# Filler matmuls on the tensor engine through the attention tail, the router's threshold search and the first expert's gather

A Trainium2 kernel in raw Bass, reviewed for correctness before it was run.

## The reference

~~~python
import numpy as np
import jax
import jax.numpy as jnp
def _softmax(x, axis=-1):
    return jax.nn.softmax(x, axis=axis)
def _gelu(x):
    return jax.nn.gelu(x, approximate=True)
def _silu(x):
    return jax.nn.silu(x)
def _sigmoid(x):
    return jax.nn.sigmoid(x)
def _layernorm(x, axis=-1, eps=1e-05):
    m = jnp.mean(x, axis=axis, keepdims=True)
    v = jnp.var(x, axis=axis, keepdims=True)
    return (x - m) / jnp.sqrt(v + eps)
def _scatter_add(tgt, idx, src, axis=0):
    return tgt.at[idx].add(src)
def _segment_sum(src, seg, n):
    return jax.ops.segment_sum(src, seg, n)
kernel_name = 'mk_flamingo_gated_d1_seqx_r4_610644'
def setup_inputs(seed: int=0):
    np.random.seed(seed)
    _w = jnp.asarray
    def _rec_inputs():
        import jax
        import jax.numpy as jnp
        _rk = jax.random.key(seed)
        x = 7.22e-05 + 1 * jax.random.normal(jax.random.fold_in(_rk, 1), (1, 2048, 256), jnp.float32)
        _lenS = 2048 - jax.random.randint(jax.random.fold_in(_rk, 7), (1,), 0, max(1, 2048 // 4) + 1, jnp.int32)
        _lenS2 = 1601 - jax.random.randint(jax.random.fold_in(_rk, 8), (1,), 0, max(1, 1601 // 4) + 1, jnp.int32)
        _ctx_1024P = jax.random.normal(jax.random.fold_in(_rk, 11), (1, 16, 256), jnp.float32)
        _ctx_1024c = jax.random.dirichlet(jax.random.fold_in(_rk, 511), 0.3 * jnp.ones((16,), jnp.float32), (1, 1601))
        _ctx_1024t = jnp.einsum('bsk,bkd->bsd', _ctx_1024c, _ctx_1024P)
        _ctx_1024t = _ctx_1024t * jax.lax.rsqrt(jnp.mean(jnp.square(_ctx_1024t)) + 1e-12) * 0.953939
        ctx_1024 = 4.13588e-05 + 0.999923 * (_ctx_1024t + 0.3 * jax.random.normal(jax.random.fold_in(_rk, 611), (1, 1601, 256), jnp.float32))
        _g = jax.random.normal(jax.random.fold_in(_rk, 9001), (2, 1), jnp.float32)
        _g = jnp.sign(_g) * jnp.maximum(jnp.abs(_g), 1.0) + (_g == 0) * 1.0
        g_xattn = _g[0]
        g_ffn = _g[1]
        return (x, ctx_1024, g_xattn, g_ffn)
    x, ctx_1024, g_xattn, g_ffn = _rec_inputs()
    def _L0_xattn_setup():
        import jax, jax.numpy as jnp
        import numpy as np
        NUM_HEADS = 8
        D_MODEL = 256
        DIM = D_MODEL // NUM_HEADS
        HEAD_DIM = DIM // NUM_HEADS
        B, S = (4, 512)
        def _split_heads(x):
            b, s, _ = x.shape
            return x.reshape(b, s, NUM_HEADS, HEAD_DIM).transpose(0, 2, 1, 3)
        key = jax.random.key(seed)
        ks = jax.random.split(key, 11)
        sd_in = 1.0 / np.sqrt(D_MODEL)
        sd_o = 1.0 / np.sqrt(DIM)
        return {'queries': jax.random.normal(ks[0], (B, S, D_MODEL), jnp.float32), 'keys': jax.random.normal(ks[1], (B, S, D_MODEL), jnp.float32), 'values': jax.random.normal(ks[2], (B, S, D_MODEL), jnp.float32), 'Wq': jax.random.normal(ks[3], (D_MODEL, DIM), jnp.float32) * sd_in, 'bq': jnp.zeros((DIM,), jnp.float32), 'Wk': jax.random.normal(ks[4], (D_MODEL, DIM), jnp.float32) * sd_in, 'bk': jnp.zeros((DIM,), jnp.float32), 'Wv': jax.random.normal(ks[5], (D_MODEL, DIM), jnp.float32) * sd_in, 'bv': jnp.zeros((DIM,), jnp.float32), 'Wo': jax.random.normal(ks[6], (DIM, D_MODEL), jnp.float32) * sd_o, 'bo': jnp.zeros((D_MODEL,), jnp.float32)}
    _L0_xattn_all = _L0_xattn_setup()
    _L0_xattn_in = {k: v for k, v in _L0_xattn_all.items() if k in ('Wq', 'bq', 'Wk', 'bk', 'Wv', 'bv', 'Wo', 'bo')}
    del _L0_xattn_all
    def _L0_ffn_setup():
        import jax, jax.numpy as jnp
        import numpy as np
        B, S, HID, DFF, E, K = (4, 512, 256, 1024, 8, 512)
        key = jax.random.key(seed)
        ks = jax.random.split(key, 4)
        sc_h = 1.0 / np.sqrt(HID)
        sc_f = 1.0 / np.sqrt(DFF)
        return {'x': jax.random.normal(ks[0], (B, S, HID), jnp.float32), 'router_w': jax.random.normal(ks[1], (HID, E), jnp.float32) * sc_h, 'router_b': jnp.zeros((E,), jnp.float32), 'w1': jax.random.normal(ks[2], (E, HID, DFF), jnp.float32) * sc_h, 'b1': jnp.zeros((E, DFF), jnp.float32), 'w2': jax.random.normal(ks[3], (E, DFF, HID), jnp.float32) * sc_f, 'b2': jnp.zeros((E, HID), jnp.float32)}
    _L0_ffn_all = _L0_ffn_setup()
    _L0_ffn_in = {k: v for k, v in _L0_ffn_all.items() if k in ('router_w', 'router_b', 'w1', 'b1', 'w2', 'b2')}
    del _L0_ffn_all
    return {'x': x, 'ctx_1024': ctx_1024, 'g_xattn': g_xattn, 'g_ffn': g_ffn, 'L0_xattn_Wq': _L0_xattn_in['Wq'], 'L0_xattn_bq': _L0_xattn_in['bq'], 'L0_xattn_Wk': _L0_xattn_in['Wk'], 'L0_xattn_bk': _L0_xattn_in['bk'], 'L0_xattn_Wv': _L0_xattn_in['Wv'], 'L0_xattn_bv': _L0_xattn_in['bv'], 'L0_xattn_Wo': _L0_xattn_in['Wo'], 'L0_xattn_bo': _L0_xattn_in['bo'], 'L0_ffn_router_w': _L0_ffn_in['router_w'], 'L0_ffn_router_b': _L0_ffn_in['router_b'], 'L0_ffn_w1': _L0_ffn_in['w1'], 'L0_ffn_b1': _L0_ffn_in['b1'], 'L0_ffn_w2': _L0_ffn_in['w2'], 'L0_ffn_b2': _L0_ffn_in['b2']}
def reference(x, ctx_1024, g_xattn, g_ffn, L0_xattn_Wq, L0_xattn_bq, L0_xattn_Wk, L0_xattn_bk, L0_xattn_Wv, L0_xattn_bv, L0_xattn_Wo, L0_xattn_bo, L0_ffn_router_w, L0_ffn_router_b, L0_ffn_w1, L0_ffn_b1, L0_ffn_w2, L0_ffn_b2):
    import jax
    import jax.numpy as jnp
    def _L0_xattn_ref(queries, keys, values, Wq, bq, Wk, bk, Wv, bv, Wo, bo):
        import jax, jax.numpy as jnp
        import numpy as np
        NUM_HEADS = 8
        D_MODEL = 256
        DIM = D_MODEL // NUM_HEADS
        HEAD_DIM = DIM // NUM_HEADS
        B, S = (4, 512)
        def _split_heads(x):
            b, s, _ = x.shape
            return x.reshape(b, s, NUM_HEADS, HEAD_DIM).transpose(0, 2, 1, 3)
        q = _split_heads(queries @ Wq + bq)
        k = _split_heads(keys @ Wk + bk)
        v = _split_heads(values @ Wv + bv)
        scale = 1.0 / np.sqrt(D_MODEL / NUM_HEADS).astype(np.float32)
        scores = jnp.einsum('bhqd,bhkd->bhqk', q, k) * scale
        attn = jax.nn.softmax(scores, axis=-1)
        o = jnp.einsum('bhqk,bhkd->bhqd', attn, v)
        b, h, s, hd = o.shape
        o = o.transpose(0, 2, 1, 3).reshape(b, s, h * hd)
        return o @ Wo + bo
    def _L0_ffn_ref(x, router_w, router_b, w1, b1, w2, b2):
        import jax, jax.numpy as jnp
        import numpy as np
        B, S, HID, DFF, E, K = (4, 512, 256, 1024, 8, 512)
        b, s, h = x.shape
        xf = x.reshape(-1, h)
        logits = xf @ router_w + router_b
        scores = jax.nn.softmax(logits, axis=-1)
        G, idx = jax.lax.top_k(scores.T, K)
        toks = xf[idx]
        h1 = jax.nn.relu(jnp.einsum('ekh,ehf->ekf', toks, w1) + b1[:, None, :])
        eo = jnp.einsum('ekf,efh->ekh', h1, w2) + b2[:, None, :]
        contrib = (eo * G[..., None]).reshape(-1, h)
        y = jnp.zeros_like(xf).at[idx.reshape(-1)].add(contrib)
        return y.reshape(b, s, h)
    x = x + jnp.tanh(g_xattn[0]) * _L0_xattn_ref(_layernorm(x, axis=-1), ctx_1024, ctx_1024, L0_xattn_Wq, L0_xattn_bq, L0_xattn_Wk, L0_xattn_bk, L0_xattn_Wv, L0_xattn_bv, L0_xattn_Wo, L0_xattn_bo)
    x = x + jnp.tanh(g_ffn[0]) * _L0_ffn_ref(_layernorm(x, axis=-1), L0_ffn_router_w, L0_ffn_router_b, L0_ffn_w1, L0_ffn_b1, L0_ffn_w2, L0_ffn_b2)
    return x
_drawn_inputs = setup_inputs
def setup_inputs(seed=0):
    import zlib
    import numpy as np
    out = dict(_drawn_inputs(seed))
    spreads = {'L0_xattn_bq': (0.0, 0.8),
     'L0_xattn_bk': (0.0, 0.8),
     'L0_xattn_bv': (0.0, 0.1),
     'L0_xattn_bo': (0.0, 0.1),
     'L0_ffn_router_b': (0.0, 0.335),
     'L0_ffn_b1': (0.0, 0.311),
     'L0_ffn_b2': (0.0, 0.1)}
    factors = {}
    for name, (base, spread) in spreads.items():
        noise = np.random.default_rng([zlib.crc32(name.encode()), seed]).standard_normal(out[name].shape)
        drawn = base * np.exp(spread * noise) if base else spread * noise
        out[name] = jnp.asarray(drawn.astype(out[name].dtype))
    for name, factor in factors.items():
        out[name] = (out[name] * factor).astype(out[name].dtype)
    return out
~~~

## The kernel before

This version passed the check below.

Parts that the change does not touch are left out, as marked.

~~~python
from contextlib import ExitStack
import numpy as np
import concourse.bass as bass
from concourse import mybir
F32 = mybir.dt.float32
F32R = mybir.dt.float32r
BF16 = mybir.dt.bfloat16
U16 = mybir.dt.uint16
I32 = mybir.dt.int32
U32 = mybir.dt.uint32
ALU = mybir.AluOpType
ACT = mybir.ActivationFunctionType
AX = mybir.AxisListType
P = 128
S = 2048
D = 256
KEYS = 1601
NH = 8
HD = 4
E = 8
TOPK = 512
FF = 1024
EPS = 1e-5
SCALE = 1.0 / np.sqrt(np.float32(D / NH))
QT = S // P
NC = 4
CT = QT // NC
CW = CT * P
NKT = -(-KEYS // P)
FULLKT = KEYS // P
KREST = KEYS - FULLKT * P
HG = 4
NG = NH // HG
KB = [(0, 512), (512, 512), (1024, 512), (1536, KREST)]
NKB = len(KB) * NG
MAXW = 401
MAXSTEP = 400
QUARTERS = 4
UQ = 2
UW = UQ * P
PARTS = CT // UQ
PER_CHUNK = NG * PARTS
UNITS = NC * PER_CHUNK
TILES = UQ * 2 * QUARTERS
LEAD = 4
PROBS = 6
ROW_V = 28
KROW_M = 24
HALF_BITS = 15
DIGIT = 3
WAYS = 1 << DIGIT
STEPS = HALF_BITS // DIGIT
SPLIT_T = 8
BIG = 4096.0
KD = D // P
NF = FF // P
UP_BANKS = (3, 4, 7)
NT = TOPK // P
PAIRS = NF // 2
LAG = 2
STEPS_F = NF - LAG
DOWN = STEPS_F + NT
C_ID, C_LOW, C_GRP = 0, 128, 256
C_MASK = 384
C_HEAD = 389
C_PT = 391
C_ONE = C_PT + 2 * QT
C_ALL = C_ONE + 128
C_IOTA = C_ALL
C_END = C_IOTA + P
def constants():
# ... lines 72 to 89 left out
    c[:, C_IOTA:] = np.arange(P)[None, :]
    digits = np.arange(1, WAYS)[None, :] << (DIGIT * np.arange(STEPS - 1, -1, -1))[:, None]
    return c, np.ascontiguousarray(np.broadcast_to(digits.astype(np.float32)[None, :, :, None], (P, STEPS, WAYS - 1, E)))
def build(nc, x, ctxt, g_x, g_f, Wq, bq, Wk, bk, Wv, bv, Wo, bo, rw, rb, w1, b1, w2, b2, cf, cdigits, out, x2d):
    x_v = x.rearrange("o (p t) d -> (o p) t d", t=QT)
# ... lines 95 to 101 left out
    with es:
        def sb(name, shape, dt=F32):
            return es.enter_context(nc.sbuf_tensor(name, shape, dt))
        def sem(name):
            return es.enter_context(nc.semaphore(name))
        cst = sb("cst", [P, C_END])
        digits = sb("digits", [P, STEPS, WAYS - 1, E])
        ident = cst[:, C_ID:C_ID + P]
        ident_bf = sb("ident_bf", [P, P], BF16)
        low_bf = sb("low_bf", [P, P], BF16)
        ones_bf = sb("ones_bf", [P, P], BF16)
# ... lines 113 to 126 left out
        def ar(name, shape, dt=F32):
            return arena.enter_context(nc.sbuf_tensor(name, shape, dt))
# ... lines 129 to 167 left out
        with nc.sbuf_tensor("ctx_sb", [P, NKT, D], F32) as ctx_sb, nc.sbuf_tensor("ctxT", [P, KD, KEYS], F32) as ctxT:
            pass
        probs = ar("probs", [P, PROBS, HG, UW])
        x2 = ar("x2", [P, CT, D])
        x2T = ar("x2T", [P, KD, CW])
        onT = ar("onT", [NH * HD, CW])
        arena.close()
        toks = sb("toks", [P, NT, D])
        tokh = sb("tokh", [P, KD, TOPK], F32R)
        tokl = sb("tokl", [P, KD, TOPK], F32R)
        hf = sb("hf", [P, 2, TOPK])
        h1h = sb("h1h", [P, NF, TOPK], F32R)
        h1l = sb("h1l", [P, NF, TOPK], F32R)
        onehot = sb("onehot", [P, P, QT], BF16)
        hit = sb("hit", [P, QT, NT], BF16)
        dat_hit = sb("dat_hit", [P, QT, NT, 5], BF16)
        posi = sb("posi", [P, E * QT], I32)
        pos_tile = sb("pos_tile", [P, E * QT], I32)
        pos_row = sb("pos_row", [P, E * QT], BF16)
        biased = sb("biased", [P, NT, D])
        eo = sb("eo", [P, NT, D])
        rmax = sb("rmax", [P, QT])
        rex = sb("rex", [P, QT, E])
        rsum = sb("rsum", [P, QT])
        score = sb("score", [P, E, QT])
        byt = sb("byt", [P, QT, E])
        bits = sb("bits", [P, 2, QT, E], I32)
        high = sb("high", [P, QT, E], U16)
        rest = sb("rest", [P, 2, QT, E])
        low = sb("low", [P, QT, E], U16)
        ge = sb("ge", [P, WAYS - 1, QT, E], BF16)
        cand = sb("cand", [P, WAYS - 1, E], U16)
        met = sb("met", [P, 2, WAYS, E])
        tops = sb("tops", [P, 2, E])
        gteq = sb("gteq", [P, 2, E * QT], BF16)
        onesw = sb("onesw", [P, 2 * E * QT])
        runs = sb("runs", [P, 2, E, QT])
        offs = sb("offs", [P, 2, E])
        posr = sb("posr", [P, 2, E * QT])
        res = sb("res", [P, E, QT])
        dat = sb("dat", [P, E, QT, 5], BF16)
        gsum = sb("gsum", [P, NT])
        gall = sb("gall", [P, E, NT])
        idx_new = sb("idx_new", [P, NT], U32)
        idx_get = sb("idx_get", [P, NT], U32)
        idx_mid = sb("idx_mid", [P, NT], U32)
        idx_put = sb("idx_put", [P, NT], U32)
        ps = es.enter_context(nc.psum_tensor("ps", [P, 8, 512], F32))
        PV, JOB = 7, 2
        CTX_BANKS = (0, 1, 3, 6)
        job = ps[:, JOB, :]
        s_cst, s_wts, s_gate, s_rwts, s_b1, s_b2 = [sem(n) for n in ("consts_in", "weights_in", "gates_in", "router_in", "b1_in", "b2_in")]
        s_x = [sem(f"x_in{c}") for c in range(NC)]
        s_ctx = [sem(f"ctx_in{c}") for c in range(4)]
        s_zero, s_wrep, s_tg, s_bob, s_bf = [sem(n) for n in ("zeroed", "weights_spread", "tanh_done", "bo_scaled", "consts_cast")]
        s_biasp, s_bias = sem("bias_psum"), sem("bias_ready")
        s_ct, s_ctt, s_ctt1 = sem("ctx_transposed"), sem("ctx_taken_low_half"), sem("ctx_taken_high_half")
        s_kp = sem("k_projected")
        s_v, s_vp = sem("v_transposed"), sem("v_ready")
        s_st1, s_mv1, s_ve1, s_rs1, s_xn = [sem(n) for n in ("ln1_stats", "ln1_mean_var", "ln1_var_eps", "ln1_rstd", "ln1_out")]
        s_st2, s_mv2, s_ve2, s_rs2, s_x2 = [sem(n) for n in ("ln2_stats", "ln2_mean_var", "ln2_var_eps", "ln2_rstd", "ln2_out")]
        s_xb = sem("x_plus_bo")
        s_T, s_Tt, s_Q = sem("xn_transposed"), sem("xn_taken"), sem("q_projected")
        s_xf, s_c1, s_t1, s_c2, s_rows, s_kpad0, s_kpad1 = [sem(n) for n in (
            "qk_biased", "qk_high", "qk_rest", "qk_middle", "qk_rows", "k_padded_group0", "k_padded_group1")]
        s_nm, s_lgr = sem("max_negated"), sem("logits_taken")
        s_mm, s_mr, s_mp, s_mpl, s_qf = [sem(n) for n in ("max_scores", "max_reduced", "max_parts", "max_placed", "q_full")]
        s_sc, s_ex, s_pv, s_o = sem("scores"), sem("probs_ready"), sem("pv_done"), sem("o_taken")
        s_S, s_rec, s_on = sem("o_transposed"), sem("rowsum_inverse"), sem("o_normalised")
        s_N, s_Nt = sem("o_back"), sem("o_back_taken")
        s_wt = sem("wo_scaled")
        s_W, s_x1, s_X, s_Xt, s_R, s_lg = [sem(n) for n in ("wo_done", "x1_ready", "x2_transposed", "x2T_taken", "router_done", "logits")]
        s_out1, s_x2st = sem("x1_stored"), sem("x2_stored")
        s_b1p, s_b1t = sem("b1_transposed"), sem("b1_ready")
        s_dve = sem("vector_chain")
        s_rd, s_re, s_cmp, s_tot, s_gteq, s_rank = [sem(n) for n in (
            "router_shifted", "router_exp", "compared", "expert_counts", "above_and_equal", "ranks")]
        s_iota = sem("iota_spread")
        s_score, s_dat = sem("router_scores"), sem("score_parts")
        s_gat = [sem(f"rows_gathered{t}") for t in range(NT)]
        s_oh, s_sl, s_slt, s_idx, s_idxt = [sem(n) for n in ("onehots", "slots", "slots_taken", "indices", "indices_taken")]
        s_ip, s_im, s_ig = sem("put_indices"), sem("middle_indices"), sem("get_indices")
        s_tr, s_th, s_tl = sem("rows_transposed"), sem("rows_high"), sem("rows_low")
        s_w1in = [sem(f"w1_in_half{h}") for h in range(2)]
        s_w2in = [sem(f"w2_in_half{h}") for h in range(2)]
        s_w1h, s_w1l, s_w2h, s_w2l = [sem(n) for n in ("w1_high", "w1_low", "w2_high", "w2_low")]
        s_hit, s_dh = sem("slot_tiles_hit"), sem("slot_data")
        s_W1, s_hf, s_hh, s_hl = sem("up_done"), sem("h_ready"), sem("h_high"), sem("h_low")
        s_dn, s_bi, s_eo, s_put = sem("down_steps"), sem("b2_added"), sem("expert_out"), sem("rows_added")
        block = es.enter_context(nc.Block())
        def kt_rows(kt):
            return P if kt < FULLKT else KREST
        def at_least(eng, s, n):
            if isinstance(n, int) and n <= 0:
                return
            eng.wait_ge(s, n)
        def apart(eng, s, n):
            at_least(eng, s, n)
            if not isinstance(n, int):
                eng.nop(nofuse=True)
        def unit(u):
            c, r = divmod(u, PER_CHUNK)
# ... lines 270 to 280 left out
        PLACE = 10
        O_THIS, O_LAST, BACK_AT, WO_AT = (2, 4), (0, 4), (0, 7), ((0, 10), (0, 12))
        XN_AT, Q_AT = ((0, 9), (0, 11)), ((1, 3), (1, 6))
        X2_AT, ROUTER_AT = ((2, 6), (2, 8)), ((2, 10), (2, 12))
        LAST = NC - 1
        HALF_O, HALF_BACK, HALF_WO, HALF_B1, HALF_X2, HALF_ROUTER = [(UNITS - 1, k) for k in (2, 3, 5, 8, 10, 12)]
        def part_of(c, half):
            return c if c < LAST else LAST + half
        def o_part(c, g, half):
            return NG * c + g + (half if (c, g) == (LAST, 1) else 0)
        def part_tiles(c, half):
            return range(CT) if c < LAST else range(UQ * half, UQ * half + UQ)
        LN1_AT, LN2_AT = ((0, 0), (0, 1), (0, 2), (0, 3)), ((1, 2), (1, 3), (1, 4), (1, 5))
        FIRST_VALUES, FIRST_KEYS, FIRST_QUERIES = (2, 6, 10, 13), (3, 7), 11
        BLOCKS = [("k", j, 0) for j in range(4)] + [("q", 0, 0)] + [("k", j, 1) for j in range(4)] + [("q", 0, 1)]
        def rows_of(c, g):
            return BLOCKS.index(("q", 0, g)) + 1 if c == 0 else NKB + NG * c + g + 1
        def split_rest(eng, op, n, half, w):
            apart(eng, s_rows, n)
# ... lines 300 to 364 left out
        def _(pool):
# ... lines 366 to 383 left out
            def add_rb(c):
                pool.wait_ge(s_rwts, 64)
                pool.wait_ge(s_lgr, 2 * (c + 1))
                rows = lg[:, CT * c:CT * c + CT, :]
                nc.gpsimd.tensor_tensor(rows, rows, rbb[:, :].unsqueeze(1).to_broadcast([P, CT, E]), ALU.add).then_inc(s_lg, 1)
            def add_bo(c):
                apart(pool, s_xn, c + 1)
                nc.gpsimd.tensor_tensor(xs[:, bass.ts(c, CT), :], xs[:, bass.ts(c, CT), :],
                                        bob[:, :].unsqueeze(1).to_broadcast([P, CT, D]), ALU.add).then_inc(s_xb, 1)
            def add_wo(c):
                pool.wait_ge(s_xb, c + 1)
# ... lines 395 to 507 left out
        def _(act):
            def take(dst, src, s):
                return nc.scalar.activation(dst, src, ACT.Copy).then_inc(s, 1)
            def qk_bias(n, half, kind, g, w, bank, s_ready, cnt_ready):
# ... lines 512 to 520 left out
                nc.scalar.activation(xf[:, half, 0:w], ps[:, bank, 0:w], ACT.Identity, bias=bias).then_inc(s_xf, 1)
            def take_v(j, g, bank=PV):
                tiles, w = (4, P) if j < 3 else (1, KREST)
                if (j, g) == (0, 0):
                    act.wait_ge(s_zero, 4)
# ... lines 526 to 535 left out
            act.wait_ge(s_cst, 16)
            nc.scalar.activation(ident_bf[:, :], ident, ACT.Copy).then_inc(s_bf, 1)
            for j in range(4):
                act.wait_ge(s_ct, KD * j + 1)
# ... lines 540 to 545 left out
                if j == 2:
                    for k in range(KD):
                        act.wait_ge(s_T, k + 1)
                        take(xnT[:, k, :], ps[:, (JOB, PV)[k], :], s_Tt)
                if j >= 2:
                    take_v(j - 2, 0)
            qk_bias(3, 1, "k", 0, KB[3][1], 5, s_kp, 4)
            take_v(2, 0)
            take_v(3, 0)
            qk_bias(4, 0, "q", 0, CW, JOB, s_Q, 1)
            act.wait_ge(s_gate, 48)
            nc.scalar.activation(tg[:, :], gates[:, :], ACT.Tanh).then_inc(s_tg, 1)
# ... lines 558 to 586 left out
            def take_o(u):
                c, g, h, r = unit(u)
                act.wait_ge(s_pv, NKT * (u + 1))
                at_least(act, s_S, NG * (c - 1) + g + 1)
                take(osb[:, g, UW * h:UW * h + UW], ps[:, PV, 0:UW], s_o)
            def q_full(u):
                c, g, h, r = unit(u)
# ... lines 594 to 656 left out
            take_N(LAST, 1, 4)
            take(iota_x[:, :, :], cst[:, C_IOTA:C_IOTA + P].unsqueeze(2).to_broadcast([P, P, QT]), s_iota)
            take_X_half(1, 0)
            act.wait_ge(s_rd, 1)
# ... lines 661 to 685 left out
        def _(dve):
# ... lines 687 to 694 left out
            for w, r in ((wk_sb, wkr), (wq_sb, wqr)):
                for k in range(KD):
                    for g in range(NG):
                        last = nc.vector.tensor_copy(
                            r[:, k, g, :].rearrange("p (h j d) -> p h j d", h=HG, d=HD)[:, :, 0:6, :],
                            w[:, k, 16 * g:16 * g + 16].rearrange("p (h d) -> p h d", d=HD).unsqueeze(2).to_broadcast([P, HG, 6, HD]))
            for g in range(NG):
                for k in range(KD):
# ... lines 703 to 801 left out
            def max_parts(u):
                dve.wait_ge(s_mr, TILES * (u + 1))
                at_least(dve, s_mpl, u)
                def spread(t, row):
                    return t[:, :, :, row].rearrange("p t (b a) -> p t a b", a=2)
                nc.vector.tensor_reduce(spread(mparts, KROW_M), mquart[:, u % 2, :, :, :, :], AX.X, ALU.max, negate=True)
                nc.vector.tensor_reduce(nmax[:, :, :].rearrange("p t (b a) -> p t a b", a=2), mquart[:, u % 2, :, :, :, :], AX.X, ALU.max,
                                        negate=True).then_inc(s_nm, 1)
                dve.wait_ge(s_nm, u + 1)
                nc.vector.tensor_tensor(mparts[:, :, :, KROW_M + 1], nmax[:, :, :], mparts[:, :, :, KROW_M], ALU.subtract).then_inc(s_mp, 1)
            def normalise(c, g, half, bank):
                n, ts = o_part(c, g, half), part_tiles(c, half) if g == 1 else range(CT)
                a, b = ts[0], ts[-1] + 1
                sums = ps[:, bank, :].rearrange("p (t h r) -> p t h r", t=CT, h=HG)
# ... lines 816 to 820 left out
                nc.vector.tensor_tensor(on[:, a:b, g, :, :], sums[:, a:b, :, 0:HD],
                                        rec[:, a:b, :].unsqueeze(3).to_broadcast([P, b - a, HG, HD]), ALU.mult).then_inc(s_on, 1)
            def residual_half(half, bank):
                dve.wait_ge(s_W, 2 * LAST + half + 1)
# ... lines 825 to 838 left out
            def w2_split(e, pair):
                f, n = 2 * pair, PAIRS * e + pair + 1
                dve.wait_ge(s_w2in[pair // 2], 16 * (e + 1))
                dve.wait_ge(s_dn, DOWN * (e - 1) + (DOWN if pair == PAIRS - 1 else f + 2))
                nc.vector.tensor_copy(w2h[:, f:f + 2, :], w2raw[:, f:f + 2, :]).then_inc(s_w2h, 1)
                dve.wait_ge(s_w2h, n)
                nc.vector.tensor_tensor(w2l[:, f:f + 2, :], w2raw[:, f:f + 2, :],
                                        w2h[:, f:f + 2, :].bitcast(F32), ALU.subtract).then_inc(s_w2l, 1)
            def take_L_half(half, bank):
                dve.wait_ge(s_R, 2 * LAST + half + 1)
                t = CT * LAST + UQ * half
                nc.vector.tensor_tensor(lg[:, t:t + UQ, :], ps[:, bank, 0:UQ * E].rearrange("p (t e) -> p t e", e=E),
                                        rbb[:, :].unsqueeze(1).to_broadcast([P, UQ, E]), ALU.add).then_inc(s_lg, 1)
            def take_b1(bank):
                dve.wait_ge(s_b1p, 1)
# ... lines 854 to 900 left out
            link(nc.vector.tensor_reduce(rmax[:, :], lg[:, :, :], AX.X, ALU.max))
            nc.vector.tensor_tensor(rex[:, :, :], lg[:, :, :], rmax[:, :].unsqueeze(2).to_broadcast([P, QT, E]),
                                    ALU.subtract).then_inc(s_rd, 1)
            nc.vector.memset(met[:, 0, 0, :], 0.0)
# ... lines 905 to 907 left out
            link(nc.vector.reciprocal(rsum[:, :], rsum[:, :]))
            link(nc.vector.tensor_tensor(byt[:, :, :], rex[:, :, :], rsum[:, :].unsqueeze(2).to_broadcast([P, QT, E]), ALU.mult))
            byt_bits = byt[:, :, :].bitcast(I32)
            link(nc.vector.tensor_scalar(bits[:, 0, :, :], byt_bits, HALF_BITS, None, ALU.logical_shift_right))
            link(nc.vector.tensor_copy(high[:, :, :], bits[:, 0, :, :]))
            def search_step(n, src, thr_to):
                m = met[:, n % 2, :, :]
                link(nc.vector.tensor_tensor(cand[:, :, :], digits[:, n % STEPS, :, :],
                                             m[:, 0, :].unsqueeze(1).to_broadcast([P, WAYS - 1, E]), ALU.add))
                for a, b in ((0, SPLIT_T), (SPLIT_T, QT)):
                    nc.vector.tensor_tensor(ge[:, :, a:b, :], src[:, a:b, :].unsqueeze(1).to_broadcast([P, WAYS - 1, b - a, E]),
                                            cand[:, :, :].unsqueeze(2).to_broadcast([P, WAYS - 1, b - a, E]), ALU.is_ge).then_inc(s_cmp, 1)
                beside_counts(n)
                dve.wait_ge(s_tot, n + 1)
# ... lines 922 to 924 left out
            def beside_counts(n):
# ... lines 926 to 929 left out
                if n == 2:
                    link(nc.vector.tensor_scalar(rest[:, 0, :, :], bits[:, 1, :, :], 1.0, None, ALU.add))
                if n == STEPS - 1:
                    link(nc.vector.memset(met[:, STEPS % 2, 0, :], 1.0))
                if n == STEPS:
                    nc.vector.tensor_copy(dat[:, :, :, 0:2], cst[:, C_PT:C_PT + 2 * QT].rearrange("p (t j) -> p t j", j=2)
                                          .unsqueeze(1).to_broadcast([P, E, QT, 2]))
                if n == STEPS + 1:
                    link(nc.vector.memset(onesw[:, :].rearrange("p (n t) -> p n t", t=QT)[:, :, 0], 0.0))
            for n in range(STEPS):
                search_step(n, high, met[:, (n + 1) % 2, 0, :] if n < STEPS - 1 else tops[:, 0, :])
            def by_t(a):
                return a.unsqueeze(1).to_broadcast([P, QT, E])
            link(nc.vector.tensor_tensor(rest[:, 1, :, :], high[:, :, :], by_t(tops[:, 0, :]), ALU.subtract))
            link(nc.vector.scalar_tensor_tensor(rest[:, 1, :, :].rearrange("p t e -> p (t e)"), rest[:, 1, :, :].rearrange("p t e -> p (t e)"),
                                                float(1 << 16), rest[:, 0, :, :].rearrange("p t e -> p (t e)"), ALU.mult, ALU.add))
            link(nc.vector.tensor_scalar(low[:, :, :], rest[:, 1, :, :], 0.0, 65535.0, ALU.max, ALU.min))
            for n in range(STEPS, 2 * STEPS):
                search_step(n, low, met[:, (n + 1) % 2, 0, :] if n < 2 * STEPS - 1 else tops[:, 1, :])
            for j, op in enumerate((ALU.is_gt, ALU.is_equal)):
                nc.vector.tensor_tensor(gteq[:, j, :].rearrange("p (e t) -> p t e", t=QT), low[:, :, :], by_t(tops[:, 1, :]), op).then_inc(s_gteq, 1)
# ... lines 951 to 956 left out
            link(nc.vector.tensor_tensor(runs[:, :, :, :].rearrange("p j e t -> p (j e) t"),
                                         runs[:, :, :, :].rearrange("p j e t -> p (j e) t"),
                                         offs[:, :, :].rearrange("p j e -> p (j e)").unsqueeze(2).to_broadcast([P, 2 * E, QT]), ALU.add))
            link(nc.vector.scalar_tensor_tensor(posr[:, :, :].rearrange("p j n -> p (j n)"), runs[:, :, :, :].rearrange("p j e t -> p (j e t)"),
                                                BIG + 1.0, ge_flat, ALU.subtract, ALU.mult))
# ... lines 962 to 966 left out
            def onehots(e, q):
# ... lines 968 to 970 left out
                nc.vector.tensor_tensor(onehot[:, :, a:a + NT], iota_x[:, :, a:a + NT],
                                        pos_row[:, n:n + NT].unsqueeze(1).to_broadcast([P, P, NT]), ALU.is_equal).then_inc(s_oh, 1)
            def hits(e):
                at_least(dve, s_sl, e)
                nc.vector.tensor_tensor(hit[:, :, :], pos_tile[:, QT * e:QT * e + QT].unsqueeze(2).to_broadcast([P, QT, NT]),
                                        iota_b[:, 0:NT].unsqueeze(1).to_broadcast([P, QT, NT]), ALU.is_equal).then_inc(s_hit, 1)
                dve.wait_ge(s_hit, e + 1)
                nc.vector.tensor_tensor(dat_hit[:, :, :, :], dat[:, e, :, :].unsqueeze(2).to_broadcast([P, QT, NT, 5]),
                                        hit[:, :, :].unsqueeze(3).to_broadcast([P, QT, NT, 5]), ALU.mult).then_inc(s_dh, 1)
            ch = chain[0]
            def slots(e):
# ... lines 982 to 985 left out
                with nc.allow_low_precision(reason="the sum of two whole numbers below 2048 is exact"):
                    nc.vector.tensor_reduce((idx_get if e == 0 else idx_new)[:, :], got[:, :, 0:2], AX.X, ALU.add).then_inc(s_idx, 1)
                nc.vector.tensor_reduce(gsum[:, :], got[:, :, 2:5], AX.X, ALU.add).then_inc(s_slt, 1)
                dve.wait_ge(s_slt, e + 1)
# ... lines 990 to 1026 left out
        def _(pe):
            mm = nc.tensor.matmul
            pe.wait_ge(s_wrep, 1)
            for j in range(2 * NG):
                last = mm(job[:, j:j + 1], bqkr[:, j, :], cst[0:1, C_ONE:C_ONE + 1], start=True, stop=True)
            last.then_inc(s_biasp, 1)
            def k_project(j, g, bank, ks=range(KD)):
                lo, w = KB[j]
                pe.wait_ge(s_ctt, 4 if g else j + 1)
                pe.wait_ge(s_ctt1, 4 if g else j + 1)
                for k in ks:
                    last = mm(ps[:, bank, 0:w], wkr[:, k, g, :], ctxT[:, k, lo:lo + w], start=(k == 0), stop=(k == KD - 1))
                if k == KD - 1:
                    last.then_inc(s_kp, 1)
            def transpose_v(j, g, bank=PV):
                n = BLOCKS.index(("k", j, g))
                tiles, w = (4, P) if j < 3 else (1, KREST)
                pe.wait_ge(s_xf, n + 1)
                if g == 0:
# ... lines 1046 to 1054 left out
            def q_project(c, g, bank, ks=range(KD)):
                pe.wait_ge(s_Tt, KD * (c + 1))
                for k in ks:
                    last = mm(ps[:, bank, :], wqr[:, k, g, :], xnT[:, k, :], start=(k == 0), stop=(k == KD - 1))
                if k == KD - 1:
                    last.then_inc(s_Q, 1)
            for j in range(4):
                for k in range(KD):
                    n = KD * j + k
                    pe.wait_ge(s_ctx[j], 16)
                    at_least(pe, (s_ctt, s_ctt1)[k], j - 1)
                    for t in range(4 if j < 3 else 1):
                        w = kt_rows(4 * j + t)
                        last = nc.tensor.transpose(ps[:, CTX_BANKS[n % 4], P * t:P * t + w], ctx_sb[0:w, 4 * j + t, P * k:P * k + P],
# ... lines 1069 to 1075 left out
                if j == 2:
                    transpose_xn(0, 0, JOB)
                    transpose_xn(0, 1, PV)
                    pe.wait_ge(s_Tt, KD)
                if j >= 2:
                    transpose_v(j - 2, 0)
            pe.wait_ge(s_xf, 2)
            k_project(3, 0, 5)
            q_project(0, 0, JOB)
            transpose_v(2, 0)
            transpose_v(3, 0)
# ... lines 1087 to 1099 left out
            def max_tile(n):
# ... lines 1101 to 1112 left out
                for b in range(2):
                    last = mm(ps[:, bank + b, 0:MAXW], qrows[band(b), g, q:q + P], kpad[band(b), g, a, lo:lo + MAXW], start=True, stop=True)
                last.then_inc(s_mm, 1)
            def place_max(u):
# ... lines 1117 to 1119 left out
                bank = next_act((s_qf, u + 1))
                mm(ps[:, bank, 0:UW], ident_bf[:, :], qrows[:, g, q:q + UW], start=True, stop=False, skip_group_check=True)
                for t in range(UQ):
                    last = mm(ps[:, bank, P * t:P * t + P], mparts[:, t, :, :].rearrange("p h r -> p (h r)"), ident_bf[:, :],
                              start=False, stop=True, skip_group_check=True)
                last.then_inc(s_mpl, 1)
            def scores(u, kt, p):
# ... lines 1127 to 1129 left out
                for b in range(2):
                    last = mm(ps[0:w, bank, UW * b:UW * b + UW], kpad[band(p), g, b, P * kt:P * kt + w],
                              qfull[band(p), g, UW * h:UW * h + UW], start=True, stop=True)
                last.then_inc(s_sc, 1)
            def pv(u, kt):
# ... lines 1135 to 1140 left out
                for hh in range(HG):
                    last = mm(ps[32 * hh:32 * hh + 32, PV, 0:UW], vp[0:w, kt, g, hh, :], probs[0:w, step % PROBS, hh, :],
                              start=(kt == 0), stop=(kt == NKT - 1))
                last.then_inc(s_pv, 1)
            def transpose_o(c, g, half, bank):
                n = PER_CHUNK * c + PARTS * (g + 1)
                pe.wait_ge(s_o, n - 1 + half if (c, g) == (LAST, 1) else n)
                for t in part_tiles(c, half) if g == 1 else range(CT):
                    last = nc.tensor.transpose(ps[:, bank, P * t:P * t + P], osb[:, g, P * t:P * t + P], ident)
                last.then_inc(s_S, 1)
# ... lines 1151 to 1156 left out
            def wo(c, half, bank):
                pe.wait_ge(s_Nt, part_of(c, half) + 1)
                for t in range(UQ * half, UQ * half + UQ):
                    last = mm(ps[:, bank, D * (t % 2):D * (t % 2) + D], onT[:, P * t:P * t + P], wo_sb[:, :], start=True, stop=True)
                last.then_inc(s_W, 1)
            def transpose_x2(c, k, bank):
# ... lines 1163 to 1172 left out
            def route(out_t, t):
                for k in range(KD):
                    last = mm(out_t, x2T[:, k, P * t:P * t + P], rw_sb[:, k, :], start=(k == 0), stop=(k == KD - 1))
                return last
            def router(c, half, bank):
                pe.wait_ge(s_Xt, KD * LAST + half + 1 if c == LAST else KD * (c + 1))
                for i in range(UQ):
                    last = route(ps[:, bank, E * i:E * i + E], UQ * half + i)
# ... lines 1181 to 1218 left out
                        pv(u, kt - 2)
                    elif u > 0:
                        pv(u - 1, NKT - 2 + kt)
                    if kt == PLACE and u + 1 < UNITS:
                        place_max(u + 1)
                    if (r, kt) == O_THIS:
                        transpose_o(c, 0, 0, next_dve((s_on, NG * c + 1)))
                    if c > 0 and (r, kt) == O_LAST:
                        transpose_o(c - 1, 1, 0, next_dve((s_on, NG * c)))
                    if c > 0 and (r, kt) == BACK_AT:
                        transpose_back(c - 1, 0, next_act((s_Nt, c)))
                    if c > 0 and (r, kt) in WO_AT:
                        half = WO_AT.index((r, kt))
                        wo(c - 1, half, next_act((s_wt, 2 * (c - 1) + half + 1)))
                    if c + 1 < NC and (r, kt) in XN_AT:
                        k = XN_AT.index((r, kt))
                        transpose_xn(c + 1, k, next_act((s_Tt, KD * (c + 1) + k + 1)))
                    if c + 1 < NC and (r, kt) in Q_AT:
                        k = Q_AT.index((r, kt))
                        q_project(c + 1, k, next_act((s_xf, NKB + NG * (c + 1) + k + 1)))
                    if c > 0 and (r, kt) in X2_AT:
                        k = X2_AT.index((r, kt))
                        transpose_x2(c - 1, k, next_act((s_Xt, KD * (c - 1) + k + 1)))
                    if c > 0 and (r, kt) in ROUTER_AT:
                        half = ROUTER_AT.index((r, kt))
                        router(c - 1, half, next_act((s_lgr, 2 * (c - 1) + half + 1)))
                    if (u, kt) == HALF_O:
                        transpose_o(LAST, 1, 0, next_dve((s_on, o_part(LAST, 1, 0) + 1)))
                    if (u, kt) == HALF_BACK:
                        transpose_back(LAST, 0, next_act((s_Nt, LAST + 1)))
                    if (u, kt) == HALF_WO:
                        wo(LAST, 0, next_dve((s_x1, LAST + 1)))
                    if (u, kt) == HALF_B1:
                        pe.wait_ge(s_b1, 16)
                        nc.tensor.transpose(ps[:, next_dve((s_b1t, 1)), 0:E * NF], b1_sb[:, :],
                                            cst[0:E * NF, C_ID:C_ID + E * NF]).then_inc(s_b1p, 1)
                    if (u, kt) == HALF_X2:
                        transpose_x2_half(0, next_act((s_Xt, KD * LAST + 1)))
                    if (u, kt) == HALF_ROUTER:
                        router(LAST, 0, next_dve((s_lg, LAST + 1)))
            for k in range(NKT - 2, NKT):
                pv(UNITS - 1, k)
            pe.wait_ge(s_ex, 2 * NKT * UNITS)
            for reader in act_readers[-3:] + dve_readers[-2:]:
                pe.wait_ge(*reader)
            transpose_o(LAST, 1, 1, 3)
            transpose_back(LAST, 1, 4)
            wo(LAST, 1, 5)
            transpose_x2_half(1, 0)
            router(LAST, 1, 2)
            for n in range(2 * STEPS):
                for t in range(QT):
                    if t % SPLIT_T == 0:
                        pe.wait_ge(s_cmp, 2 * n + t // SPLIT_T + 1)
                    last = mm(ps[:, 1, 0:(WAYS - 1) * E], ones_bf[:, :], ge[:, :, t, :], start=(t == 0), stop=(t == QT - 1))
                last.then_inc(s_tot, 1)
            pe.wait_ge(s_gteq, 2)
            mm(ps[:, 3, 0:2 * P], low_bf[:, :], gteq[:, :, :].rearrange("p j n -> p (j n)"), start=True, stop=False, skip_group_check=True)
            mm(ps[:, 3, P:2 * P], ones_bf[:, :], gteq[:, 0, :], start=False, stop=True, skip_group_check=True).then_inc(s_rank, 1)
            pe.wait_ge(s_dat, 4)
            def fill_slots(e):
                pe.wait_ge(s_dh, e + 1)
                at_least(pe, s_slt, e)
                for t in range(QT):
                    if t % NT == 0:
                        pe.wait_ge(s_oh, QT // NT * e + t // NT + 1)
                    last = mm(ps[:, 0, 0:5 * NT], onehot[:, :, t], dat_hit[:, t, :, :].rearrange("p s j -> p (s j)"),
                              start=(t == 0), stop=(t == QT - 1))
                last.then_inc(s_sl, 1)
            def transpose_rows(e):
                at_least(pe, s_tl, KD * e)
                for t in range(NT):
                    pe.wait_ge(s_gat[t], 16 * (e + 1))
                    for k in range(KD):
                        last = nc.tensor.transpose(ps[:, 1 + k, P * t:P * t + P], toks[:, t, P * k:P * k + P], ident)
                        if t == NT - 1:
                            last.then_inc(s_tr, 1)
            fill_slots(0)
            fill_slots(1)
            transpose_rows(0)
            def up(e, f):
                n = NF * e + f
                pe.wait_ge(s_w1h, PAIRS * e + f // 2 + 1)
                pe.wait_ge(s_w1l, PAIRS * e + f // 2 + 1)
                at_least(pe, s_hf, n - 2)
                terms = [(w, r, k) for k in range(KD) for w, r in ((w1h, tokh), (w1l, tokh), (w1h, tokl))]
                for m, (w, r, k) in enumerate(terms):
                    if f == 0:
                        pe.wait_ge(s_tl if r is tokl else s_th, KD * e + k + 1)
                    last = mm(ps[:, UP_BANKS[f % 3], :], w[:, k, P * f:P * f + P], r[:, k, :], start=(m == 0), stop=(m == len(terms) - 1))
                last.then_inc(s_W1, 1)
            def down(e, f, t):
                out_t = ps[:, 5 + t // 2, D * (t % 2):D * (t % 2) + D]
                for m, (h, w) in enumerate(((h1h, w2h), (h1h, w2l), (h1l, w2h))):
                    last = mm(out_t, h[:, f, P * t:P * t + P], w[:, f, :], start=(f == 0 and m == 0 and t % 2 == 0),
                              stop=(f == NF - 1 and m == 2), skip_group_check=True)
                return last
            def down_ready(e, f):
                pe.wait_ge(s_w2h, PAIRS * e + f // 2 + 1)
                pe.wait_ge(s_w2l, PAIRS * e + f // 2 + 1)
                pe.wait_ge(s_hl, NF * e + f + 1)
            for e in range(E):
                for f in range(NF):
                    up(e, f)
                    if f == NF - 1 and e + 1 < E:
                        transpose_rows(e + 1)
                    if f >= LAG:
                        down_ready(e, f - LAG)
                        if f == LAG:
                            at_least(pe, s_bi, NT * e)
                        for t in range(NT):
                            last = down(e, f - LAG, t)
                        last.then_inc(s_dn, 1)
                    if f == NF - 2 and e + 2 < E:
                        fill_slots(e + 2)
                for f in range(NF - LAG, NF):
                    down_ready(e, f)
                for t in range(NT):
                    for f in range(NF - LAG, NF):
                        last = down(e, f, t)
                    last.then_inc(s_dn, 1)
INS = ["x", "ctx_1024", "g_xattn", "g_ffn", "L0_xattn_Wq", "L0_xattn_bq", "L0_xattn_Wk", "L0_xattn_bk", "L0_xattn_Wv",
       "L0_xattn_bv", "L0_xattn_Wo", "L0_xattn_bo", "L0_ffn_router_w", "L0_ffn_router_b", "L0_ffn_w1", "L0_ffn_b1",
       "L0_ffn_w2", "L0_ffn_b2"]
def kernel(**inputs):
# ... lines 1344 to 1348 left out
    args = [nc.dram_tensor(n, a.shape, mybir.dt.from_np(a.dtype), kind="ExternalInput").ap() for n, a in arrays.items()]
    out = nc.dram_tensor("out", (1, S, D), F32, kind="ExternalOutput").ap()
    x2d = nc.dram_tensor("x2_rows", (S, D), F32, kind="Internal").ap()
# ... lines 1352 to 1355 left out
~~~

## The change

After the attention loop the tensor engine has long waits: layer norm, the router, the radix search for the top 512 tokens per expert, and the first row gather. The change defines `keep_busy(n)`, which issues n throwaway 512-column bf16 matmuls of the identity into a PSUM bank that is idle in this stretch. The engine thus stays active and its clock gate stays open. The counts are sized to each gap, and no semaphore is touched, so results and synchronisation stay as they were.

~~~diff
--- before.py
+++ after.py
@@ -212,9 +212,9 @@
         idx_get = sb("idx_get", [P, NT], U32)
         idx_mid = sb("idx_mid", [P, NT], U32)
         idx_put = sb("idx_put", [P, NT], U32)
         ps = es.enter_context(nc.psum_tensor("ps", [P, 8, 512], F32))
-        PV, JOB = 7, 2
+        PV, JOB, SPARE = 7, 2, 7
         CTX_BANKS = (0, 1, 3, 6)
         job = ps[:, JOB, :]
         s_cst, s_wts, s_gate, s_rwts, s_b1, s_b2 = [sem(n) for n in ("consts_in", "weights_in", "gates_in", "router_in", "b1_in", "b2_in")]
         s_x = [sem(f"x_in{c}") for c in range(NC)]
@@ -1260,22 +1260,32 @@
                 pv(UNITS - 1, k)
             pe.wait_ge(s_ex, 2 * NKT * UNITS)
             for reader in act_readers[-3:] + dve_readers[-2:]:
                 pe.wait_ge(*reader)
+            def keep_busy(n):
+                for _ in range(n):
+                    mm(ps[:, SPARE, :].rearrange("p (r c) -> p r c", c=P), ident_bf[:, :], ident_bf[:, :].unsqueeze(1).to_broadcast([P, 4, P]), start=True, stop=True)
             transpose_o(LAST, 1, 1, 3)
+            keep_busy(3)
             transpose_back(LAST, 1, 4)
+            keep_busy(3)
             wo(LAST, 1, 5)
+            keep_busy(16)
             transpose_x2_half(1, 0)
+            keep_busy(3)
             router(LAST, 1, 2)
+            keep_busy(13)
             for n in range(2 * STEPS):
                 for t in range(QT):
                     if t % SPLIT_T == 0:
                         pe.wait_ge(s_cmp, 2 * n + t // SPLIT_T + 1)
                     last = mm(ps[:, 1, 0:(WAYS - 1) * E], ones_bf[:, :], ge[:, :, t, :], start=(t == 0), stop=(t == QT - 1))
                 last.then_inc(s_tot, 1)
+                keep_busy(9 if n == STEPS - 1 else 5)
             pe.wait_ge(s_gteq, 2)
             mm(ps[:, 3, 0:2 * P], low_bf[:, :], gteq[:, :, :].rearrange("p j n -> p (j n)"), start=True, stop=False, skip_group_check=True)
             mm(ps[:, 3, P:2 * P], ones_bf[:, :], gteq[:, 0, :], start=False, stop=True, skip_group_check=True).then_inc(s_rank, 1)
+            keep_busy(15)
             pe.wait_ge(s_dat, 4)
             def fill_slots(e):
                 pe.wait_ge(s_dh, e + 1)
                 at_least(pe, s_slt, e)
@@ -1292,10 +1302,14 @@
                     for k in range(KD):
                         last = nc.tensor.transpose(ps[:, 1 + k, P * t:P * t + P], toks[:, t, P * k:P * k + P], ident)
                         if t == NT - 1:
                             last.then_inc(s_tr, 1)
+                    if e == 0:
+                        keep_busy(3)
             fill_slots(0)
+            keep_busy(6)
             fill_slots(1)
+            keep_busy(4)
             transpose_rows(0)
             def up(e, f):
                 n = NF * e + f
                 pe.wait_ge(s_w1h, PAIRS * e + f // 2 + 1)
~~~

## The check

The check is the build for the chip, then a run in the instruction-level simulator with its race detector on. The run must end, and the outputs must be finite and agree with the reference within bounds. The ways it can end:

A. it passes
B. a data race: two accesses to the same memory (SBUF, PSUM or DRAM) that nothing orders, a PSUM bank conflict among them
C. a semaphore race: a wait that different increments can meet, or an increment or clear that is not ordered with a wait and can change what the wait sees
D. deadlock or hang: instructions wait on each other for ever, whether the build finds the cycle, the simulator stops, or the run times out
E. NaN or inf turns up in an output or on the way
F. wrong values: finite, but they differ from the reference by more than the check allows
G. a read of memory that was never written or still holds another tile's data, or an access out of bounds
H. the build refuses the kernel: no space, an operand or instruction that the hardware rules do not allow, or a check of the builder such as low-precision accumulation
I. the chip stops the program with an error

## The review, before the run

**Bank 7 against its earlier reader.** This is the riskiest point, because `SPARE` equals `PV`, the accumulator that `take_o` drains on the scalar engine. The fillers carry no wait of their own, so they need an earlier PE wait that covers the last `take_o`.
- The first filler follows `transpose_o(LAST, 1, 1, 3)`, which runs `pe.wait_ge(s_o, n - 1 + half ...)`.
- With c=3, g=1, half=1: n = 4·3 + 2·2 = 16, so the wait is for 16.
- `UNITS` is 4·4 = 16 and `take_o` increments `s_o` once per unit, so 16 means the last drain has completed.
- The fillers write all 512 columns, while `take_o` reads only 0:256. The shown readers of the upper half of bank 7 are the early `xnT` copy and `take_v`. Both are scalar-engine work from the start of the kernel, ahead of the last `take_o` in a FIFO engine.
- A filler placed one line higher would have raced with `take_o`. Here it does not.

**Bank 7 against later users.** The tail uses bank 3 (o transpose, ranks), 4 (back), 5 (wo), 0 (x2, slots), 2 (router), 1 (search), 1 and 2 (rows), and 5 and 6 (down). Bank 7 returns only in `UP_BANKS = (3, 4, 7)`, at `up(0, 2)`. That is a later PE matmul with `start=True`, so it overwrites filler data. The Trainium skill's page on PSUM says PE writes land in issue order. The reader of that bank waits on `s_W1`, which increments only after the real group. `at_least(pe, s_hf, n - 2)` asks for nothing at n=2, but the only unread earlier contents are fillers from the same engine.

**Open accumulation groups.** A filler's start flag clears written bits over bank 7 only.
- The `pv` groups have all stopped at `kt == NKT - 1` before the first filler.
- The search, rank and slot groups lie in banks 1, 3 and 0. Each filler call follows the closing matmul.
- The fillers inside `transpose_rows(0)` sit between transposes into banks 1 and 2, which do not accumulate.
- Each filler is its own `start=True, stop=True` group, so the next one finds none open.

**Bank collisions.** While fillers run, the shown code has ACT and DVE reading the tail banks above, none of them 7. Hidden tail lines could in principle use bank 7 as scratch, but no shown line passes 7 to a tail reader.

**Operands.** `ident_bf` is a full [128, 128] bf16 tensor allocated outside `arena`, so the expert buffers do not overlay it. It is written once under `s_bf`, and `place_max` has already used it on PE in every unit. No filler reads unwritten bytes.

**Shapes.** The output is `[128, 4, 128]` fp32, 512 columns, exactly one bank. The moving operand is `[128, 4, 128]` with a zero step on the middle dimension. The existing search already passes a three-dimensional moving operand, `ge[:, :, t, :]`. The zero step on a matmul operand is new here, but it is a read pattern with dim 0 still stepping partitions, and nothing in the notes forbids it. This is the place that deserves the least trust after the bank reuse.

**Semaphores.** `keep_busy` neither waits nor increments. Every `last.then_inc` still refers to the original matmul, since `keep_busy` does not assign `last`. Wait counts such as `2 * n + t // SPLIT_T + 1` on `s_cmp` and `n + 1` on `s_tot` are unchanged.

**Progress.** The fillers add 3+3+16+3+13, then 9·5+9=54, then 15, 6, 4 and 4·3=12: 129 matmuls in all. They cannot block, and the added time is small against a hang limit.

**Numerics.** Filler output is never read, so no value changes.

Chances: A 92%, B 3%, C 0.5%, D 0.5%, E 0.5%, F 1%, G 0.5%, H 1.5%, I 0.5%.
Forecast: A

## The result

The version passed the check.

## An earlier try

An earlier version of this change failed with a data race:

~~~text
RaceCondition: Single-core race (core 0)
WRITE(toks) without proper synchronization with prior op READ(kpad) which is PE instruction #2764, but this WRITE is only synchronized with PE instructions through #2758. The current op is SDMA packets on SWDGE queue 0 (qPoolDynamic) engines 0,1,2,3,4,5,6,7,8,9,10,11,12,13,14,15 (#0 on engine 0).
Prior Instruction I-8033 :  PE Matmult out=[dt.float32@ps_set+3584:[[4096, 128], [1, 512]]] in=[dt.bfloat16@kpad_set:[[6404, 128], [1, 512]], dt.bfloat16@ident_bf_set:[[128, 128], [1, 128]]] start_tensor_calc=True stop_tensor_calc=True tile_size=(128, 128) tile_position=(0, 0) 
Current Instruction I-424 :  PL DMACopy out=[dt.float32@toks_set:[[1024, 128], [1, 256]]] in=[dt.float32@x2_rows_set:[[256, 2048], [1, 256]], dt.uint32@idx_get_set:[[4, 128], [1, 1]], R[Pool_last_index_422]] queue=qPoolDynamic mode=Copy oob_is_err=True cce_op=AluOpType.bypass single_packet=False ant_dge_precooked=False  update:S[rows_gathered0]+=16
~~~

From that version to this one:

~~~diff
--- before.py
+++ after.py
@@ -1257,19 +1257,19 @@
                     if (u, kt) == HALF_ROUTER:
                         router(LAST, 0, next_dve((s_lg, LAST + 1)))
             for k in range(NKT - 2, NKT):
                 pv(UNITS - 1, k)
             pe.wait_ge(s_ex, 2 * NKT * UNITS)
             for reader in act_readers[-3:] + dve_readers[-2:]:
                 pe.wait_ge(*reader)
             def keep_busy(n):
                 for _ in range(n):
-                    mm(ps[:, SPARE, :], ident_bf[:, :], kpad[:, 0, 0, 0:512], start=True, stop=True)
+                    mm(ps[:, SPARE, :].rearrange("p (r c) -> p r c", c=P), ident_bf[:, :], ident_bf[:, :].unsqueeze(1).to_broadcast([P, 4, P]), start=True, stop=True)
             transpose_o(LAST, 1, 1, 3)
             keep_busy(3)
             transpose_back(LAST, 1, 4)
             keep_busy(3)
             wo(LAST, 1, 5)
             keep_busy(16)
             transpose_x2_half(1, 0)
             keep_busy(3)
             router(LAST, 1, 2)
~~~

## Which parts matter

Each of these was run through the same check:

- the change without its part at lines 1275 to 1275 (from `pe.wait_ge(s_gteq, 2)`) of the kernel before: passed the check

## Why

The change adds 129 PE matmuls that nothing reads. The places to look for a break are the bank they write, the operand they read, and the builder's rules for that operand. The run passed, so the build took the new access pattern and the race detector found no unordered pair.

**The operand decides.** In the earlier try the moving operand was `kpad[:, 0, 0, 0:512]`, and it failed with a data race. The message sets `WRITE(toks)` by the row gather against `READ(kpad)` by a filler. The two names therefore share bytes: `toks = sb("toks", [P, NT, D])` stands after `arena.close()`, and it took space that `kpad` had held.

The gather was ordered behind PE only through #2758, while the filler read was #2764. The gather raises `rows_gathered0` on completion and uses `idx_get`, which `slots` fills for e == 0. That chain starts at `fill_slots(0)`, which ends in `last.then_inc(s_sl, 1)`. The next call is `keep_busy(6)`, and the gap between the two numbers is also six. This fits fillers issued after the increment, although the message does not name the call.

A filler increments nothing, so a later writer cannot wait on the filler itself; it needs an increment from a PE instruction issued after the filler. The gather's order through #2758 covers the fillers before that point and not those after it. An operand whose storage is reused during the tail is exposed wherever the new writer waits for no such later increment. `ident_bf` comes from `sb(...)` on the outer stack before the arena, and `arena.close()` does not release it. The only shown write to it is the early `nc.scalar.activation(ident_bf[:, :], ident, ACT.Copy).then_inc(s_bf, 1)`. `place_max` has read it on PE long before. In that version-to-version change, the operand line is the only line altered, so the earlier failure is pinned to the operand.

**Bank 7 on entry.** `SPARE` equals `PV`, which `take_o` drains. `transpose_o(LAST, 1, 1, 3)` waits on `s_o` for n - 1 + half, with n = 4·3 + 2·2 = 16 and half = 1, hence 16. With 16 units and one increment in each `take_o`, the last drain has completed before the first filler. A filler placed above that call would have no shown wait covering the last drain (not run).

**Bank 7 on exit.** The next user is `up(0, 2)`, since `UP_BANKS[2]` is 7. It is a later PE group that begins with `start=True`, and its reader follows `s_W1`, which only the real group raises. The guard `if e == 0:` matters here. Without it, fillers would run in `transpose_rows(1)`, which comes after `up(0, 7)`. That step waited only for `s_hf` ≥ 5, so the read of bank 7 from `up(0, 5)`, the sixth, would not be covered by that wait. This is worked out from the code (not run).

**Accumulation groups.** Each filler writes bank 7 with `start=True, stop=True`. The search uses bank 1, the ranks bank 3 and the slots bank 0, and each filler call stands after the closing matmul of the group before it. No group open in bank 7 is cut.

**Semaphores.** `keep_busy` does not wait, increment or assign `last`. All counts are those of the kernel before.

**The part left out.** Without the insertion before `pe.wait_ge(s_gteq, 2)`, which is the 54 fillers of the search loop, the check also passed. Those fillers are not needed for the result or the ordering.

**What is not settled.** Neither passing run shows whether the fillers save time or whether the counts fit the gaps. Other banks for `SPARE` and other persistent operands are not run.

## On a chip

The pass says nothing of the purpose, which is speed: the Trainium skill's page on TensorE describes an activity window that runs freely, and it warns that the point of warming varies between runs, so fixed filler counts need timing on a chip. No run on a chip is shown, so agreement there, and the cost of fillers that delay real PE work, remain open.

## The review in hindsight

The forecast was right. The step that decided it is "`ident_bf` is a full [128, 128] bf16 tensor allocated outside `arena`, so the expert buffers do not overlay it": the earlier try failed on exactly that kind of overlay, with `kpad` under `toks`. The bank 7 step was also sound, with the `s_o` wait worked out to 16.

One flaw is the order of risk. The review put the bank first and the zero-step operand second, and gave the operand's lifetime a short paragraph. It did not say that the reads of a matmul with no increment are ordered before a later writer of the same bytes on another engine or queue through an increment from a later PE instruction, which makes the operand as risky as the output bank. The gather into `toks`, running while fillers are issued, was the writer to name.

## What to carry to other kernels

When instructions that signal nothing are added, check what they read as carefully as what they write: a later writer on another engine or queue cannot wait on them directly, so for each writer that reuses their operand's storage, check whether its wait rests on an increment of a compute instruction or a drain (not of a trailing nop) issued after the last of them on the same engine, or whether nothing reuses that storage while they may run. The tool's message above shows such a read racing with a DMA into a buffer allocated over the old operand, and moving the read to a persistent tensor removed the race. For the output bank, count the wait that covers its last reader before the first filler, and find the next writer and reader after the last one.
